# A change to a kernel

A Trainium2 kernel in raw Bass. Each change is traced through the code before it is run; then its result is given, and at the end why.

## The inputs

The reference program's inputs, by name, type and shape:

~~~text
L0_attn_x: float32 [2, 1024, 128]
L0_attn_qkv_w: float32 [384, 128]
L0_attn_qkv_b: float32 [384]
L0_attn_out_w: float32 [128, 128]
L0_attn_out_b: float32 [128]
L0_ffn_ln1_weight: float32 [128]
L0_ffn_ln1_bias: float32 [128]
L0_ffn_ln2_weight: float32 [128]
L0_ffn_ln2_bias: float32 [128]
L0_ffn_qkv_weight: float32 [256, 128]
L0_ffn_proj_weight: float32 [128, 128]
L0_ffn_router_weight: float32 [128, 8]
L0_ffn_moe_w1: float32 [8, 128, 512]
L0_ffn_moe_w2: float32 [8, 512, 128]
~~~

## The kernel

This version passes the check below. Parts that the changes do not touch are left out, as marked.

~~~python
from contextlib import ExitStack
import concourse.bass as bass
from concourse import mybir
F32 = mybir.dt.float32
BF16 = mybir.dt.bfloat16
U32 = mybir.dt.uint32
ALU = mybir.AluOpType
ACT = mybir.ActivationFunctionType
AX = mybir.AxisListType
P = 128
S = 2
N = 1024
D = 128
H = 16
DH = D // H
NB = N // P
NT = S * NB
HALF = N // 2
QUARTER = N // 4
RING = 3
TURN_COLS = 32
GROUP = 4
KEPT = 2 * GROUP
SCALE = float(DH) ** -0.5
PARTS = 3
PRODUCTS = PARTS * PARTS * DH
ROW_ALIBI = PRODUCTS
ROW_MAX = ROW_ALIBI + 3 * NB
K_MAX = ROW_MAX
K_EXP = ROW_MAX + PARTS
SLOTS = 4
SAVED = (48, 16, 16, 48)
FIRST = 4
PIECE_BANK = (6, 0, 1, 5, 1, 2, 7, 0)
V_BANK = (2, 7, 6, 0)
TURN_BANK = (4, 5, 3, 4)
W_BANK, LATE_BANK = 3, 1
TC = 4
CHUNKS = NT // TC
LAST = CHUNKS - 1
PER_S = CHUNKS // S
UNITS_C = H // 2
UNITS = CHUNKS * UNITS_C
PAIRS_C = UNITS_C // 2
PAIRS = CHUNKS * PAIRS_C
HALVES = 2 * UNITS
HALVES_C = 2 * UNITS_C
EXPERTS = 8
TOP = 2
CAP = 640
CT = CAP // P
F = 512
FT = F // P
KV = 8
QKV = 256
EPS = 1e-5
LAST_BANKS = (6, 7, 2, 3, 4)
XW = D + 2
TO = D
WEIGHT = D + 1
SMALL_DMAS = 9
WEIGHT_DMAS = 4
FILLS = EXPERTS + TOP * NT // 8
SCATTERS = 4
# ... lines 65 to 67 left out
STAGES = SCATTER3 + 1
ENTRIES = {PROJECT: 1, T1: 1, QKV_MM: 2, ATT_T: 1, PROJECT2: 1, T2: 1, LOGITS: 1, RANK: 1}
AT = (
# ... lines 71 to 77 left out
TAIL = ([(stage, LAST - 1) for stage in range(T2, ROUTE_B + 1)]
# ... lines 79 to 82 left out
def hooks(half):
    for c in range(LAST):
        for stage in range(STAGES):
            if AT[c // PER_S].get(stage, HALVES) == half - HALVES_C * (c + 1):
                yield stage, c
def ring_places():
# ... lines 89 to 98 left out
    for stage, c in TAIL:
        if stage in ENTRIES:
            late[stage, c] = n
            n += ENTRIES[stage]
    return exps, late
EXP_PLACE, LATE_PLACE = ring_places()
def head_of(m, e):
    u = m % UNITS_C
    return 4 * (u // 2) + 2 * e + u % 2
def loads_by(m):
    return sum(5 + 5 * (k == 0) + (k % UNITS_C < SLOTS) for k in range(m % SLOTS, m + 1, SLOTS))
def body(nc, t):
    with ExitStack() as ctx:
        def sb(name, shape, dt=F32):
            return ctx.enter_context(nc.sbuf_tensor(name, shape, dt))
        def sem(name):
            return ctx.enter_context(nc.semaphore(name))
        ps = ctx.enter_context(nc.psum_tensor("ps", [P, 8, 512], F32))
# ... lines 117 to 121 left out
        before, ones = sb("before", [P, P], BF16), sb("ones", [P, P], BF16)
# ... lines 123 to 129 left out
        bias_qk, bias_q_scaled = sb("bias_qk", [P, 2]), sb("bias_q_scaled", [P, 1])
        parts = sb("parts", [P, 4, PARTS, 512], BF16)
        v_all = sb("v_all", [P, S * H, NB, DH])
        q_stacks = sb("q_stacks", [K_EXP, SLOTS, N], BF16)
# ... lines 134 to 142 left out
        qkv = sb("qkv", [P, NT, QKV])
        x_t = qkv[:, 0:8, :].rearrange("p a n -> p (a n)")
        proj = qkv[:, 8:12, :].rearrange("p (b a) n -> p b (a n)", b=2)
        rest = qkv[:, 12:16, :].rearrange("p (b a) n -> p b (a n)", b=2)
        got = qkv
        heads = sb("heads", [P, 2, 2, 2, QUARTER])
        proj_rest = heads[:].rearrange("p b q k n -> p (b q) (k n)")
        turned = sb("turned", [P, 2, TC * P])
        moved = sb("moved", [P, 2, TC * P])
# ... lines 152 to 187 left out
        w_turned, w_kept = sem("w_turned"), sem("w_kept")
        x_turned, x_kept = sem("x_turned"), [sem(f"x_kept{g}") for g in range(NT // 4)]
        ld_columns, bq_ready, b_added = sem("ld_columns"), sem("bq_ready"), sem("b_added")
        qk_ready, qf_ready, q1_ready, r1_ready, q2_ready, q3_ready = (
            sem("qk_ready"), sem("qf_ready"), sem("q1_ready"), sem("r1_ready"), sem("q2_ready"), sem("q3_ready"))
        rest_left, rest_middle, rest_low = sem("rest_left"), sem("rest_middle"), sem("rest_low")
        rest_saved, first_loaded = sem("rest_saved"), sem("first_loaded")
        parts_saved = [sem(f"parts_saved{b}") for b in range(4)]
        v_ready, v_kept, v_zeros, v_ones = sem("v_ready"), sem("v_kept"), sem("v_zeros"), sem("v_ones")
        loaded = [sem(f"loaded{k}") for k in range(SLOTS)]
# ... lines 198 to 200 left out
        mx_full, mx_used = sem("mx_full"), sem("mx_used")
# ... lines 202 to 224 left out
        h_full, h_kept = sem("h_full"), sem("h_kept")
        y_full, y_kept = sem("y_full"), sem("y_kept")
        tile_full, tile_kept = sem("tile_full"), sem("tile_kept")
        y_sent = [sem(f"y_sent{u}") for u in range(2)]
        fetched = [sem(f"fetched{g}") for g in range(CHUNKS)]
        normed, written = sem("normed"), sem("written")
        q_dram, k_dram, out_dram, max_dram = t["q_dram"], t["k_dram"], t["out_dram"], t["max_dram"]
        xd, yt = t["xd"], t["yt"]
        E_ = EXPERTS
        block = ctx.enter_context(nc.Block())
        def tiles(c):
            return range(TC * c, TC * (c + 1))
        def chunk(c):
            return slice(TC * c, TC * (c + 1))
        def max_pair(k):
            first_bank = RING + 2 * (k % 2)
            return ps[:, first_bank:first_bank + 2, :]
        ps_o = ps[:, 7, 0:QUARTER]
        def turn_of(m):
            return m // SLOTS + 1
        def piece(y):
            s, k = y // 4, y % 4
            return s, (0, 1, 1, 0)[k], (0, 0, 1, 1)[k]
        def first_copies(y, e):
            c, half = piece(y)[1:]
            rows = slice(DH * head_of(0, e), DH * head_of(0, e) + DH)
            for i in range(PARTS):
                to = slice(PARTS * DH * i, PARTS * DH * (i + 1))
                if c == 0:
                    yield (q_stacks[to, 0, HALF * e:HALF * (e + 1)],
                           parts[rows, y, i, :].unsqueeze(1).broadcast_to([DH, PARTS, HALF]))
                else:
                    yield k_stacks[to, 0, e, HALF * half:HALF * (half + 1)], parts[rows, y, :, :]
        def each_expert(eng, body):
            body(0, 0)
            with eng.Fori(0, (E_ - 4) // 2) as turn:
                for u in (1, 2):
                    body(turn * 2 + u, u % 2)
            for e in range(E_ - 3, E_):
                body(e, e % 2)
        def has(e, ahead):
            return not isinstance(e, int) or e + ahead < E_
        @block.sync
        def _(sp):
            for g in range(NT // 4):
                s, blk = 4 * g // NB, 4 * g % NB
                sp.dma_start(x_tok[:, 4 * g:4 * g + 4, :], t["x"][s, blk * P:(blk + 4) * P, :].rearrange(
# ... lines 272 to 277 left out
            sp.dma_start(bias_all[:].rearrange("p h c d -> p (h c d)"),
                         t["qkv_b"].partition_broadcast(P)).then_inc(ld_bias, 16)
            def save(y):
                s, c, half = piece(y)
                cols = slice(half * 512, (half + 1) * 512)
                if c == 0:
                    for b, ready in enumerate((q1_ready, q2_ready, q3_ready)):
                        sp.wait_ge(ready, y + 1)
                        sp.dma_start(q_dram[s, :, b, :, cols], parts[:, y % 4, b, :]).then_inc(parts_saved[y % 4], 16)
                else:
                    sp.wait_ge(q3_ready, y + 1)
                    sp.dma_start(k_dram[s, :, :, :, cols].rearrange("h d p n -> (h d) p n"),
                                 parts[:, y % 4, :, :]).then_inc(parts_saved[y % 4], 16)
            def first_stack(y):
                sp.wait_ge(q3_ready, y + 1)
                for out, src in first_copies(y, 0):
                    sp.dma_start(out, src).then_inc(loaded[0], 16)
            def load_tables(m):
                slot, half, h = m % SLOTS, (m // UNITS_C) % 2, head_of(m, 0)
                sp.dma_start(k_stacks[ROW_ALIBI:ROW_MAX, slot, :, :],
                             t["c_alibi_k"][h:h + 3:2].rearrange("e r n -> r e n")).then_inc(loaded[slot], 16)
                if m % UNITS_C < SLOTS:
                    sp.dma_start(q_stacks[ROW_ALIBI:ROW_MAX, slot, :].rearrange("r (e n) -> r e n", e=2),
                                 t["c_alibi_q"][:, HALF * half:HALF * (half + 1)].unsqueeze(1).broadcast_to(
                                     [ROW_MAX - ROW_ALIBI, 2, HALF])).then_inc(loaded[slot], 16)
            def load_parts(m):
                slot, s, half = m % SLOTS, m // (2 * UNITS_C), (m // UNITS_C) % 2
                for e in range(2):
                    h = head_of(m, e)
                    sp.dma_start(q_stacks[0:PRODUCTS, slot, HALF * e:HALF * (e + 1)],
                                 q_dram[s, h, :, :, HALF * half:HALF * (half + 1)].rearrange(
                                     "p d n -> (p d) n").unsqueeze(1).broadcast_to([PARTS * DH, PARTS, HALF])
                                 ).then_inc(loaded[slot], 16)
                    sp.dma_start(k_stacks[0:PRODUCTS, slot, e, :],
                                 k_dram[s, h].rearrange("d p n -> (d p) n").unsqueeze(0).broadcast_to(
                                     [PARTS, PARTS * DH, N])).then_inc(loaded[slot], 16)
            def load_max(m):
                b = m % 2
                sp.wait_ge(max_swapped, m + 1)
                sp.dma_start(max_dram[b], max_turned[:, b, :]).then_inc(max_saved[b], 16)
                sp.wait_ge(max_saved[b], 16 * (m // 2) + 16)
                sp.dma_start(q_stacks[ROW_MAX:K_EXP, m % SLOTS, :].rearrange("a (i b r) -> a i b r", i=NB, b=4),
                             max_dram[b].rearrange("(b a i) r -> a i b r", b=4, a=4)[0:PARTS]
                             ).then_inc(max_loaded[m % SLOTS], 16)
            def send_out(p):
                sp.wait_ge(o_kept, p + 1)
                sp.dma_start(out_dram[p].rearrange("r a n -> a r n"), out_t[:, p % 2, :]).then_inc(out_sent[p % 2], 16)
            def load_heads(c, first, last):
                for p in range(max(PAIRS_C * c + last - 2, 0), PAIRS_C * c + last):
                    sp.wait_ge(out_sent[p % 2], 16 * (p // 2 + 1))
                rows = slice(P // PAIRS_C * first, P // PAIRS_C * last)
                sp.dma_start(heads[rows, c % 2].rearrange("p q k n -> p (q k n)"),
                             out_dram[PAIRS_C * c + first:PAIRS_C * c + last].rearrange(
                                 "p r (e a) n -> (p r e) (a n)", e=2)).then_inc(heads_loaded, 16)
            for m in range(3):
                load_tables(m)
            for y in range(3):
                first_stack(y)
                save(y)
            for b in range(3):
                sp.wait_ge(parts_saved[b], SAVED[b])
            load_parts(1)
            save(3)
            load_parts(2)
            load_max(0)
            for m in range(UNITS):
                if m % UNITS_C == 1 and m > UNITS_C:
                    load_heads(m // UNITS_C - 1, 0, PAIRS_C)
                if m + 3 < UNITS:
                    if m > 0:
                        sp.wait_ge(ring_full, EXP_PLACE[m - 1, NB - 1, 1] + 1)
                    if m + 3 == UNITS_C:
                        sp.wait_ge(parts_saved[3], SAVED[3])
                    if m + 3 == PER_S * UNITS_C:
                        sp.wait_ge(rest_saved, sum(SAVED))
                    load_tables(m + 3)
                    load_parts(m + 3)
                if m + 1 < UNITS:
                    load_max(m + 1)
                if m % 2 == 0 and m >= 2:
                    send_out(m // 2 - 1)
            load_heads(LAST, 0, PAIRS_C - 1)
            send_out(PAIRS - 1)
            load_heads(LAST, PAIRS_C - 1, PAIRS_C)
            def load_w(e, u):
                one = bass.ds(e, 1)
                sp.dma_start(w1[u][:], t["w1"][one].rearrange("o h f -> (o h) f")).then_inc(w_loaded[u], 16)
                sp.dma_start(w2[u][:], t["w2"][one].rearrange("o (a p) h -> p (o a) h", p=P)).then_inc(w_loaded[u], 16)
            def load_x(e, u):
                sp.dma_start(x_in[u], xd.rearrange("(e a p) w -> e p a w", a=CT, p=P)[bass.ds(e, 1)]
                             .rearrange("o p a w -> (o p) a w")).then_inc(x_loaded[u], 16)
            sp.wait_ge(scattered, 16 * TOP * NT)
            load_x(0, 0)
            load_x(1, 1)
            def body(e, u):
                if has(e, 2):
                    sp.wait_ge(e_kept, e + 1)
                    load_x(e + 2, u)
                    sp.wait_ge(y_full, e + 1)
                    load_w(e + 2, u)
# ... lines 378 to 390 left out
        def _(pool):
            pool.dma_start(distance[:], t["c_distance"]).then_inc(ld_const, 16)
            pool.dma_start(slope_eye[:, 0:4, :], t["c_slope_eye"][0:4].rearrange("h p n -> p h n")).then_inc(ld_const, 16)
            pool.dma_start(k_stacks[ROW_MAX:K_EXP, :, :, :].rearrange("r k e n -> r (k e) n"),
                           t["c_minus"].unsqueeze(1).broadcast_to([PARTS, 2 * SLOTS, N])).then_inc(ld_const, 16)
            pool.dma_start(wo_nat[:], t["out_w"]).then_inc(late_w, 16)
            pool.dma_start(wq_nat[:], t["qkv_w2"].rearrange("(a p) d -> p a d", p=P)).then_inc(late_w, 16)
            pool.dma_start(wp_nat[:], t["proj_w"]).then_inc(late_w, 16)
            pool.memset(v_unit[:], 0.0).then_inc(v_zeros, 1)
            pool.memset(max_parts[:], 0.0).then_inc(v_zeros, 1)
            pool.memset(no_bits[:], 0.0).then_inc(v_zeros, 1)
            pool.wait_ge(v_zeros, 3)
            for k in range(SLOTS):
                r = k % 2
                pool.memset(v_unit[:, k, :, :, 16 + DH * r:16 + DH * (r + 1)], 1.0).then_inc(v_ones, 1)
            pool.wait_ge(v_ones, SLOTS)
            pool.wait_ge(late_w, 48)
            pool.tensor_copy(wo_order[:].rearrange("p (g r e) -> p g r e", g=PAIRS_C, e=2),
                             wo_nat[:].rearrange("p (g e r) -> p g r e", g=PAIRS_C, e=2)).then_inc(wo_ordered, 1)
            for y in range(3):
                pool.wait_ge(q3_ready, y + 1)
                for out, src in first_copies(y, 1):
                    pool.dma_start(out, src).then_inc(first_loaded, 16)
            def split_rest(y):
                s, c, half = piece(y)
                k, b = y - FIRST, y % 4
                cols = slice(half * 512, (half + 1) * 512)
                pool.wait_ge(q1_ready, y + 1)
                if k == 0:
                    pool.wait_ge(q3_ready, FIRST)
                pool.tensor_tensor(rest[:, y % 2, :], proj_rest[:, k, :], parts[:, b, 0, :],
                                   ALU.subtract).then_inc(rest_left, 1)
                pool.wait_ge(rest_left, k + 1)
                pool.tensor_copy(parts[:, b, 1, :], rest[:, y % 2, :]).then_inc(rest_middle, 1)
                pool.wait_ge(rest_middle, k + 1)
                pool.tensor_tensor(parts[:, b, 2, :], rest[:, y % 2, :], parts[:, b, 1, :],
                                   ALU.subtract).then_inc(rest_low, 1)
                pool.wait_ge(rest_low, k + 1)
                if c == 0:
                    for i in range(PARTS):
                        pool.dma_start(q_dram[s, :, i, :, cols], parts[:, b, i, :]).then_inc(rest_saved, 16)
                else:
                    pool.dma_start(k_dram[s, :, :, :, cols].rearrange("h d p n -> (h d) p n"),
                                   parts[:, b, :, :]).then_inc(rest_saved, 16)
            def copy_v(m):
                slot, r, first = m % SLOTS, m % 2, m // (2 * UNITS_C) * H + head_of(m, 0)
                pool.tensor_copy(v_unit[:, slot, :, :, DH * r:DH * (r + 1)],
                                 v_all[:, first:first + 3:2, :, :].rearrange("p e j d -> p j e d")).then_inc(v_copied, 1)
            def split_max(m):
                b = m % 2
                src, rst, out = row_max[:, b, :], max_rest[:, b, :], max_parts[:, b, :]
                pool.wait_ge(mx_used, NB * m + NB)
                if m >= 2:
                    pool.wait_ge(max_swapped, m - 1)
                pool.tensor_tensor(out[:, 0:NB], src, no_bits[:], ALU.add).then_inc(split, 1)
                pool.wait_ge(split, 3 * m + 1)
                pool.tensor_tensor(rst, src, out[:, 0:NB], ALU.subtract).then_inc(split, 1)
                pool.wait_ge(split, 3 * m + 2)
                pool.tensor_tensor(out[:, NB:2 * NB], rst, no_bits[:], ALU.add).then_inc(split, 1)
                pool.wait_ge(split, 3 * m + 3)
                pool.tensor_tensor(out[:, 2 * NB:3 * NB], rst, out[:, NB:2 * NB], ALU.subtract).then_inc(max_split, 1)
            def fetch(m):
                if m < 2:
                    split_rest(6 + m)
                if m == 2:
                    pool.dma_start(out_b[:], t["out_b"].partition_broadcast(P)).then_inc(late_row, 16)
                if m == 4:
                    pool.wait_ge(late_row, 16)
                    pool.wait_ge(x_turned, NT // 4)
                    pool.tensor_tensor(x_tok[:], x_tok[:], out_b[:].unsqueeze(1).broadcast_to([P, NT, D]),
                                       ALU.add).then_inc(b_added, 1)
                if m == 0:
                    pool.memset(ones[:], 1.0)
                    pool.memset(minus_half[:], -0.5).then_inc(half_set, 1)
                    pool.memset(zeros[:], 0.0).then_inc(late_set, 1)
                    pool.memset(blank[:], 0.0).then_inc(late_set, 1)
                    pool.wait_ge(late_set, 2)
                    pool.memset(blank[:, :, TO:TO + 1], float(TOP * NT * P)).then_inc(late_set, 1)
                    with nc.allow_non_contiguous_dma(reason="one value per partition"):
                        for i, n in enumerate(("ln1_w", "ln1_b", "ln2_w", "ln2_b")):
                            pool.dma_start(ln[:, i:i + 1], t[n].rearrange("(d o) -> d o", o=1)).then_inc(small_loaded, 16)
                if m == 1:
                    pool.dma_start(router[:], t["router"]).then_inc(small_loaded, 16)
                    pool.dma_start(before[:], t["c_before"]).then_inc(small_loaded, 16)
                    pool.dma_start(expert_rank[:], t["c_experts"][0].partition_broadcast(P)).then_inc(small_loaded, 16)
                    pool.dma_start(expert_base[:], t["c_experts"][1].partition_broadcast(P)).then_inc(small_loaded, 16)
                    pool.dma_start(to_row[:], t["c_to_row"]).then_inc(small_loaded, 16)
                if m in (2, 3):
                    u = m - 2
                    pool.dma_start(w1[u][:], t["w1"][u]).then_inc(expert_w_loaded, 16)
                    pool.dma_start(w2[u][:], t["w2"][u].rearrange("(a p) h -> p a h", p=P)).then_inc(expert_w_loaded, 16)
                if m == 4:
                    pool.wait_ge(late_set, 3)
                if 4 <= m < 4 + EXPERTS:
                    e = m - 4
                    pool.dma_start(xd[e * CAP:(e + 1) * CAP, :].rearrange("(p a) w -> p (a w)", p=P),
                                   blank[:].rearrange("p a w -> p (a w)")).then_inc(filled, 16)
                i, rows = m - 4 - EXPERTS, 8 * P
                if 0 <= i < TOP * NT * P // rows:
                    pool.dma_start(yt[i * rows:(i + 1) * rows, :].rearrange("(p a) d -> p (a d)", p=P),
                                   zeros[:]).then_inc(filled, 16)
                if m == UNITS_C:
                    pool.wait_ge(small_loaded, 16 * SMALL_DMAS)
                    for k in range(TOP):
                        pool.tensor_copy(row_of[k][:, :, TO], to_row[:, k, :]).then_inc(rows_ready, 1)
            def inverse_root(i, src, c):
                pool.wait_ge(var_ready[src], c + 1)
                if c == 0:
                    pool.wait_ge(half_set, 1)
                pool.tensor_scalar(var_eps[i][:, chunk(c)], mv[src][:, chunk(c), 1], EPS, None,
                                   ALU.add).then_inc(var_raised[i], 1)
                pool.wait_ge(var_raised[i], c + 1)
                pool.tensor_tensor(rstd[i][:, chunk(c)], var_eps[i][:, chunk(c)], minus_half[:],
                                   ALU.pow).then_inc(rstd_ready[i], 1)
            def root_of_normed(c):
                mine = (slice(None), chunk(c))
                for k in range(2):
                    pool.wait_ge(rstd_ready[0] if k == 0 else unit_var, c + 1)
                    pool.tensor_tensor(normed_var[mine], mv[0][:, chunk(c), 1] if k == 0 else normed_var[mine],
                                       rstd[0][mine], ALU.mult).then_inc(unit_var if k == 0 else normed_var_ready, 1)
                pool.wait_ge(normed_var_ready, c + 1)
                pool.tensor_scalar(var_eps[1][mine], normed_var[mine], EPS, None, ALU.add).then_inc(var_raised[1], 1)
                pool.wait_ge(var_raised[1], c + 1)
                pool.tensor_tensor(rstd[1][mine], var_eps[1][mine], minus_half[:], ALU.pow).then_inc(rstd_ready[1], 1)
# ... lines 515 to 549 left out
                    pool.wait_ge(x2_ready, c + 1)
                    pool.tensor_copy(row_of[1][:, chunk(c), 0:D], row_of[0][:, chunk(c), 0:D]).then_inc(rows_ready, 1)
                    pool.wait_ge(hid2_ready, c + 1)
                    pool.tensor_tensor(x_tok[:, chunk(c), :].rearrange("p a d -> p (a d)"),
                                       x_tok[:, chunk(c), :].rearrange("p a d -> p (a d)"),
                                       hid[:, b].rearrange("p a d -> p (a d)"), ALU.add).then_inc(base_ready, 1)
                if SCATTER0 <= stage <= SCATTER3:
                    if stage == SCATTER0:
                        if c == 0:
                            pool.wait_ge(filled, 16 * FILLS)
                        pool.wait_ge(rows_ready, TOP + c + 1)
                        pool.wait_ge(slots_ready, c + 1)
                    first = (stage - SCATTER0) * TOP * TC // SCATTERS
                    for i in range(first, first + TOP * TC // SCATTERS):
                        k, j = i // TC, i % TC
                        pool.indirect_dma_start(
                            out=xd, out_offset=bass.IndirectOffsetOnAxis(ap=slot_u[c][:, k, j:j + 1], axis=0),
                            in_=row_of[k][:, TC * c + j, :], in_offset=None, bounds_check=E_ * CAP - 1,
                            oob_is_err=False).then_inc(scattered, 16)
            pool.wait_ge(v_kept, 2)
            copy_v(0)
            copy_v(1)
            copy_v(2)
            split_rest(4)
            pool.dma_start(slope_eye[:, 4:H, :], t["c_slope_eye"][4:H].rearrange("h p n -> p h n")).then_inc(ld_slopes, 16)
            split_max(0)
            split_rest(5)
            split_max(1)
            for m in range(UNITS):
                for stage, c in hooks(2 * m):
                    late(stage, c)
                if m + 3 < UNITS:
                    if m > 0:
                        pool.wait_ge(pv_done, NB * m)
                    copy_v(m + 3)
                fetch(m)
                for stage, c in hooks(2 * m + 1):
                    late(stage, c)
                if m + 2 < UNITS:
                    split_max(m + 2)
            for stage, c in TAIL:
                late(stage, c)
            def body(e, u):
                for a in range(CT):
                    if e == E_ - 1:
                        pool.wait_ge(tile_kept, a + 1)
                    elif a == 0:
                        pool.wait_ge(y_kept, e + 1)
                    pool.indirect_dma_start(
                        out=yt, out_offset=bass.IndirectOffsetOnAxis(ap=y_to[u][:, a:a + 1], axis=0),
                        in_=y_out[u][:, a, :], in_offset=None, bounds_check=TOP * NT * P - 1,
                        oob_is_err=False).then_inc(y_sent[u], 16)
# ... lines 602 to 606 left out
        def _(pe):
            def turn_tokens(g):
                pe.wait_ge(ld_x[g], 16)
                for j in range(4):
                    mm = pe.transpose(ps[:, TURN_BANK[g], j * P:(j + 1) * P], x_tok[:, 4 * g + j, :], ident[:])
                mm.then_inc(x_turned, 1)
            def project(y):
                s, c, half = piece(y)
                g = s * 2 + half
                pe.matmul(ps[:, PIECE_BANK[y], :], w_t[:, c, :], x_t[:, g * 512:(g + 1) * 512],
                          start=True, stop=True).then_inc(qk_ready, 1)
            def project_v(g):
                for j in range(4):
                    tile = 4 * g + j
                    mm = pe.matmul(ps[:, V_BANK[g], j * P:(j + 1) * P], x_t[:, tile * P:(tile + 1) * P], w_t[:, 2, :],
                                   start=True, stop=True)
                mm.then_inc(v_ready, 1)
            pe.wait_ge(ld_w, 32)
            for a in range(3):
                mm = pe.transpose(ps[:, W_BANK, a * P:(a + 1) * P], w_nat[:, a, :], ident[:])
            mm.then_inc(w_turned, 1)
            turn_tokens(0)
            turn_tokens(1)
            pe.wait_ge(w_kept, 3)
            pe.wait_ge(x_kept[0], 1)
            project(0)
            project(1)
            pe.wait_ge(x_kept[1], 1)
            project(2)
            project_v(0)
            project_v(1)
            turn_tokens(2)
            turn_tokens(3)
            project(3)
            pe.wait_ge(qf_ready, 2)
            pe.wait_ge(x_kept[2], 1)
            project_v(2)
            pe.wait_ge(x_kept[3], 1)
            project_v(3)
            def first_work(i):
                if i in (1, 2, 3, 4):
                    y = FIRST + i - 1
                    if y == 4:
                        pe.wait_ge(qf_ready, 3)
                    if y in (5, 6, 7):
                        pe.wait_ge(v_kept, (1, 2, 4)[y - 5])
                    project(y)
                if i == 5:
                    pe.wait_ge(late_w, 48)
                    pe.wait_ge(wo_ordered, 1)
                    pe.wait_ge(qf_ready, 5)
                    pe.transpose(ps[:, LATE_BANK, 0:P], wo_order[:], ident[:])
                    for a in range(2):
                        pe.transpose(ps[:, LATE_BANK, (1 + a) * P:(2 + a) * P], wq_nat[:, a, :], ident[:])
                    pe.transpose(ps[:, LATE_BANK, 3 * P:4 * P], wp_nat[:], ident[:]).then_inc(late_turned, 1)
            def scores(out, lhs, rhs, m, e, blk, on_diagonal):
                mm = pe.matmul(out, lhs, rhs, start=True, stop=not on_diagonal)
                if on_diagonal:
                    a = P * (blk % 4)
                    mm = pe.matmul(out[:, a:a + P], slope_eye[:, head_of(m, e), :], distance[:], start=False, stop=True)
                return mm
            def max_half(m, i, h):
                k, slot, e = NB * m + i, m % SLOTS, i // 4
                if h == 0 and k >= 2:
                    pe.wait_ge(mx_used, k - 1)
                mm = scores(max_pair(k)[:, h, :], q_stacks[0:K_MAX, slot, P * i:P * (i + 1)],
                            k_stacks[0:K_MAX, slot, e, HALF * h:HALF * (h + 1)], m, e, i, (m // UNITS_C) % 2 == h)
                if h == 1:
                    mm.then_inc(mx_full, 1)
            def ring_bank(n):
                if n >= RING:
                    pe.wait_ge(ring_read, n - RING + 1)
                return ps[:, n % RING, :]
            def exp_half(m, j, e):
                slot = m % SLOTS
                scores(ring_bank(EXP_PLACE[m, j, e]), k_stacks[0:K_EXP, slot, e, P * j:P * (j + 1)],
                       q_stacks[0:K_EXP, slot, HALF * e:HALF * (e + 1)], m, e, j,
                       (m // UNITS_C) % 2 == j // 4).then_inc(ring_full, 1)
# ... lines 685 to 697 left out
            def late(stage, c):
                if stage not in ENTRIES:
                    return
                b, n = c % 2, LATE_PLACE[stage, c]
                if stage == PROJECT:
# ... lines 703 to 721 left out
                if stage == ATT_T:
                    if c < PER_S:
                        mm = pe.matmul(ring_bank(n), wv_t[:], turned[:, b, :], start=True, stop=True)
                    else:
                        pe.wait_ge(att_ready, c - PER_S + 1)
                        out = ring_bank(n)
# ... lines 728 to 759 left out
            pe.wait_ge(ld_const, 16 * 3)
            pe.wait_ge(x_kept[3], 1)
            for m in range(2):
                pe.wait_ge(loaded[m], 16 * loads_by(m))
                for i in range(NB):
                    if m == 0 and i == GROUP:
                        pe.wait_ge(first_loaded, 16 * 3 * PARTS)
                    if m == 0 and i == 1:
                        pe.wait_ge(qf_ready, 4)
# ... lines 769 to 797 left out
            def turn_x(e, u):
                pe.wait_ge(x_loaded[u], (e // 2 + 1) * 16 if isinstance(e, int) else (e - u) * 8 + 16)
                if not (isinstance(e, int) and e < 1):
                    pe.wait_ge(e_kept, e)
                for a in range(CT):
                    mm = pe.transpose(ps[:, a // 4, (a % 4) * P:(a % 4 + 1) * P], x_in[u][:, a, 0:D], ident[:])
                mm.then_inc(e_turned, 1)
            def up(e, u):
                pe.wait_ge(e_kept, e + 1)
                if not (isinstance(e, int) and e < 2):
                    pe.wait_ge(w_loaded[u], e // 2 * 32 if isinstance(e, int) else (e - u) * 16)
                for f in range(FT):
                    if not (isinstance(e, int) and e == 0 and f < 2):
                        pe.wait_ge(h_kept, e * FT + (f - 1))
                    for h in range(2):
                        mm = pe.matmul(ps[:, 2 + 2 * (f % 2) + h, 0:CAP // 2], w1[u][:, f * P:(f + 1) * P],
                                       x_in_t[u][:, h * CAP // 2:(h + 1) * CAP // 2], start=True, stop=True)
                    mm.then_inc(h_full, 1)
            def down(e, u):
                if not (isinstance(e, int) and e < 1):
                    pe.wait_ge(y_kept, e)
                for f in range(FT):
                    pe.wait_ge(h_kept, e * FT + (f + 1))
                    for a in range(CT):
                        mm = pe.matmul(ps[:, 6 + a // 4, (a % 4) * P:(a % 4 + 1) * P],
                                       act_t[u][:, f, a * P:(a + 1) * P], w2[u][:, f, :],
                                       start=(f == 0 and a % 4 == 0), stop=(f == FT - 1 and a in (3, CT - 1)))
                mm.then_inc(y_full, 1)
# ... lines 826 to 829 left out
            def down_last(e, u):
                pe.wait_ge(h_kept, e * FT + FT)
                pe.wait_ge(y_kept, e)
                for a in range(CT):
                    for f in range(FT):
                        mm = pe.matmul(ps[:, LAST_BANKS[a], 0:P], act_t[u][:, f, a * P:(a + 1) * P], w2[u][:, f, :],
                                       start=(f == 0), stop=(f == FT - 1))
                    mm.then_inc(tile_full, 1)
            def body(e, u):
                if has(e, 1):
                    turn_x(e + 1, 1 - u)
                if isinstance(e, int) and e == E_ - 1:
                    down_last(e, u)
                    return
                down(e, u)
                if has(e, 1):
                    up(e + 1, 1 - u)
            each_expert(pe, body)
        @block.scalar
        def _(act):
            act.dma_start(ident[:], t["c_ident"]).then_inc(ld_w, 16)
            act.dma_start(w_nat[:], t["qkv_w"].rearrange("(a p) d -> p a d", p=P)).then_inc(ld_w, 16)
            act.wait_ge(x_turned, 1)
            act.copy(x_t[:, 0:512], ps[:, TURN_BANK[0], :]).then_inc(x_kept[0], 1)
            def project(y):
                c, b = piece(y)[1], y % 2
                out = proj[:, b, :] if y < FIRST else proj_rest[:, y - FIRST, :]
                act.wait_ge(qk_ready, y + 1)
                if 2 <= y < FIRST:
                    act.wait_ge(r1_ready, y - 1)
                act.activation(out, ps[:, PIECE_BANK[y], :], ACT.Identity,
                               bias=(bias_q_scaled[:, 0:1] if c == 0 else bias_qk[:, 1:2]),
                               scale=(SCALE if c == 0 else 1.0)).then_inc(qf_ready, 1)
                act.wait_ge(qf_ready, y + 1)
                if y >= 4:
                    act.wait_ge(parts_saved[y % 4], SAVED[y % 4])
                act.copy(parts[:, y % 4, 0, :], out).then_inc(q1_ready, 1)
            def second_part(y):
                act.wait_ge(r1_ready, y + 1)
                act.copy(parts[:, y % 4, 1, :], rest[:, y % 2, :]).then_inc(q2_ready, 1)
            act.wait_ge(bq_ready, 1)
            project(0)
            project(1)
            second_part(0)
            project(2)
            second_part(1)
            second_part(2)
            project(3)
            second_part(3)
            act.wait_ge(loaded[0], 16 * loads_by(0))
            act.wait_ge(first_loaded, 16 * 3 * PARTS)
            for y in range(FIRST, 8):
                project(y)
            act.wait_ge(late_turned, 1)
            act.copy(wo_t[:], ps[:, LATE_BANK, 0:P]).then_inc(late_kept, 1)
            act.copy(wq_t[:], ps[:, LATE_BANK, P:3 * P]).then_inc(late_kept, 1)
            act.copy(wp_t[:], ps[:, LATE_BANK, 3 * P:4 * P]).then_inc(late_kept, 1)
            for r in range(2):
                act.copy(wv_t[:].rearrange("p (g r d) -> p g r d", g=KV, r=2)[:, :, r],
                         ps[:, LATE_BANK, P:3 * P].rearrange("p (g c) -> p g c", g=KV)[:, :, 24:32]
                         ).then_inc(late_kept, 1)
            def exponent(m, j, e):
                n, k = EXP_PLACE[m, j, e], NB * m + j
                act.wait_ge(ring_full, n + 1)
                if e == 0 and k >= KEPT:
                    act.wait_ge(pv_done, k - KEPT + 1)
                act.activation(probs[:, k % KEPT, HALF * e:HALF * (e + 1)], ps[:, n % RING, :],
                               ACT.Exp).then_inc(ring_read, 1)
            def keep_out(p):
                act.wait_ge(pv_done, NB * (2 * p + 2))
                if p >= 2:
                    act.wait_ge(out_sent[p % 2], 16 * (p // 2))
                act.copy(out_t[:, p % 2, :], ps_o).then_inc(o_kept, 1)
            def late(stage, c):
                b = c % 2
# ... lines 905 to 916 left out
                if stage not in ENTRIES:
                    return
                n = LATE_PLACE[stage, c]
                act.wait_ge(ring_full, n + 1)
                bank = ps[:, n % RING, :]
                if stage in (PROJECT, PROJECT2):
                    act.copy(moved[:, b, :], bank).then_inc(ring_read, 1)
                if stage == T1:
                    if c == 0:
# ... lines 926 to 928 left out
                if stage == QKV_MM:
                    for h in range(2):
                        act.wait_ge(ring_full, n + h + 1)
                        act.copy(qkv[:, TC * c + 2 * h:TC * c + 2 * h + 2, :].rearrange("p b n -> p (b n)"),
                                 ps[:, (n + h) % RING, :]).then_inc(ring_read, 1)
                if stage == ATT_T:
                    act.copy(turned[:, b, :], bank).then_inc(ring_read, 1)
                if stage == T2:
                    act.activation(turned[:, b, :], bank, ACT.Identity, bias=ln[:, 3:4],
                                   scale=ln[:, 2:3]).then_inc(ring_read, 1)
                if stage == LOGITS:
                    act.copy(logit_in[:].rearrange("p a e -> p (a e)"), bank[:, 0:TC * EXPERTS]).then_inc(ring_read, 1)
                if stage == RANK:
                    act.copy(rank[:], bank[:, 0:TC * EXPERTS]).then_inc(ring_read, 1)
            for m in range(UNITS):
                for j in range(NB):
# ... lines 945 to 954 left out
            def body(e, u):
                for f in range(FT):
                    act.wait_ge(h_full, e * FT + (f + 1))
                    if not (isinstance(e, int) and e < 2) and f == 0:
                        act.wait_ge(y_full, e - 1)
                    act.activation(act_t[u][:, f, :].rearrange("p (h n) -> p h n", h=2),
                                   ps[:, 2 + 2 * (f % 2):4 + 2 * (f % 2), 0:CAP // 2],
                                   ACT.Gelu).then_inc(h_kept, 1)
# ... lines 963 to 974 left out
        def _(dve):
            dve.wait_ge(w_turned, 1)
            for c in range(3):
                dve.tensor_copy(w_t[:, c, :].rearrange("p (h d) -> p h d", h=H),
                                ps[:, W_BANK, 0:3 * D].rearrange("p (h c d) -> p c h d", h=H, c=3)[:, c]
                                ).then_inc(w_kept, 1)
            def keep_turned(g):
                dve.wait_ge(x_turned, g + 1)
                dve.tensor_copy(x_t[:, g * 512:(g + 1) * 512], ps[:, TURN_BANK[g], :]).then_inc(x_kept[g], 1)
            keep_turned(1)
            dve.wait_ge(ld_columns, 32)
            dve.tensor_scalar(bias_q_scaled[:], bias_qk[:, 0:1], SCALE, None, ALU.mult).then_inc(bq_ready, 1)
            def third_part(y):
                dve.wait_ge(q2_ready, y + 1)
                dve.wait_ge(r1_ready, y + 1)
                dve.tensor_tensor(parts[:, y % 4, 2, :], rest[:, y % 2, :], parts[:, y % 4, 1, :],
                                  ALU.subtract).then_inc(q3_ready, 1)
            def second_left(y):
                dve.wait_ge(q1_ready, y + 1)
                if y >= 2:
                    dve.wait_ge(q3_ready, y - 1)
                dve.tensor_tensor(rest[:, y % 2, :], proj[:, y % 2, :], parts[:, y % 4, 0, :],
                                  ALU.subtract).then_inc(r1_ready, 1)
            def keep_v(g):
                s, blk = g // 2, 4 * (g % 2)
                dve.wait_ge(v_ready, g + 1)
                for a in range(4):
                    last = dve.tensor_tensor(
                        v_all[:, s * H:(s + 1) * H, blk + a, :],
                        ps[:, V_BANK[g], a * P:(a + 1) * P].rearrange("p (h d) -> p h d", h=H),
                        bias_all[:, :, 2, :], ALU.add)
                last.then_inc(v_kept, 1)
            for y in range(3):
                second_left(y)
                if y >= 1:
                    third_part(y - 1)
            third_part(2)
            keep_turned(2)
            dve.wait_ge(ld_bias, 16)
            keep_v(0)
            keep_turned(3)
            second_left(3)
            keep_v(1)
            third_part(3)
            keep_v(2)
            keep_v(3)
            def reduce_row(m, i):
                k = NB * m + i
                dve.wait_ge(mx_full, k + 1)
                dve.tensor_reduce(row_max[:, m % 2, i:i + 1], max_pair(k).rearrange("p a n -> p (a n)"),
                                  AX.X, ALU.max).then_inc(mx_used, 1)
            def swap_max(m):
                b = m % 2
                dve.wait_ge(max_split, m + 1)
                if m >= 2:
                    dve.wait_ge(max_saved[b], 16 * (m // 2))
                dve.transpose(max_turned[:, b, :], max_parts[:, b, :]).then_inc(max_swapped, 1)
            n = [0]
            def done(ins):
                n[0] += 1
                ins.then_inc(chain, 1)
                dve.wait_ge(chain, n[0])
            def norm_stats(i, src, c):
                for j in range(TC):
                    last = dve.bn_stats(stats[:, j, :], src[:, j, :])
                done(last)
                for j, a in enumerate(tiles(c)):
                    last = dve.bn_aggr(mv[i][:, a, :], stats[:, j, :])
                last.then_inc(var_ready[i], 1)
            def head_cols(first_tile, lo):
                return qkv[:, first_tile:first_tile + TC, :].rearrange("p b (g c) -> p b g c", g=KV)[:, :, :, lo:lo + DH]
            def query_head(a, pos, r):
                return a[:, :, pos, :].rearrange("p b (g r d) -> p b r g d", g=KV, r=2)[:, :, r]
            def top_one(k, left):
                bc = lambda a: a[:].unsqueeze(2).broadcast_to([P, TC, EXPERTS])
                order = expert_rank[:].rearrange("p (a e) -> p a e", e=EXPERTS)
                done(dve.tensor_reduce(top[k][:], left[:], AX.X, ALU.max))
                done(dve.tensor_tensor(cand[:], left[:], bc(top[k]), ALU.is_equal))
                done(dve.tensor_tensor(cand[:], cand[:], order, ALU.mult))
                done(dve.tensor_reduce(best[:], cand[:], AX.X, ALU.max))
                done(dve.tensor_tensor(hot[k], order, bc(best), ALU.is_equal))
# ... lines 1056 to 1165 left out
            def keep_x(e, u):
                dve.wait_ge(e_turned, e + 1)
                if not (isinstance(e, int) and e < 2):
                    dve.wait_ge(h_full, e * FT - FT)
                    dve.wait_ge(y_kept, e - 1)
                dve.tensor_copy(columns[u][:], x_in[u][:, :, TO:XW])
                dve.tensor_scalar(x_in_t[u], ps[:, 0:2, :].rearrange("p a n -> p (a n)")[:, 0:CAP],
                                  ln[:, 2:3], ln[:, 3:4], ALU.mult, ALU.add).then_inc(e_kept, 1)
            def keep_y(e, u):
                dve.wait_ge(y_full, e + 1)
                if not (isinstance(e, int) and e < 2):
                    dve.wait_ge(y_sent[u], (e - u) * (16 * CT // 2))
                dve.wait_ge(e_kept, e + 1)
                dve.tensor_copy(y_to[u][:], columns[u][:, :, 0])
                for a in range(CT):
                    last = dve.tensor_scalar(y_out[u][:, a, :], ps[:, 6 + a // 4, (a % 4) * P:(a % 4 + 1) * P],
                                             columns[u][:, a, 1:2], None, ALU.mult)
                last.then_inc(y_kept, 1)
# ... lines 1184 to 1216 left out
def constants():
    import numpy as np
    def bf16_bits(a):
        return (np.asarray(a, np.float32).view(np.uint32) >> 16).astype(np.uint16)
    n = np.arange(N)
    lo, hi = n % P, n // P * P
# ... lines 1223 to 1229 left out
    distance = -np.abs(np.arange(P)[:, None] - np.arange(P)[None, :])
    rows, cols = np.arange(P)[:, None], np.arange(P)[None, :]
    experts_ = np.arange(EXPERTS)
    return {
        "c_ident": eye.astype(np.float32),
        "c_alibi_q": bf16_bits(alibi_q),
        "c_alibi_k": bf16_bits(alibi_k),
        "c_minus": bf16_bits(-np.ones((PARTS, N))),
        "c_slope_eye": bf16_bits(slope[:, None, None] * eye[None]),
        "c_distance": bf16_bits(distance),
        "c_before": bf16_bits(rows < cols),
        "c_experts": np.stack([np.tile(EXPERTS - experts_, TC),
                               np.tile(CAP * experts_ - EXPERTS * CAP, TC)]).astype(np.float32),
# ... lines 1243 to 1245 left out
def program(nc, t):
    t["q_dram"] = nc.dram_tensor("q_dram", [S, H, PARTS, DH, N], BF16).ap()
    t["k_dram"] = nc.dram_tensor("k_dram", [S, H, DH, PARTS, N], BF16).ap()
    t["out_dram"] = nc.dram_tensor("out_dram", [PAIRS, 2 * DH, 8, QUARTER], F32).ap()
    t["max_dram"] = nc.dram_tensor("max_dram", [2, P, TURN_COLS], BF16).ap()
    t["xd"] = nc.dram_tensor("xd", [EXPERTS * CAP, XW], F32).ap()
    t["yt"] = nc.dram_tensor("yt", [TOP * NT * P, D], F32).ap()
    body(nc, t)
NAMES = {
# ... lines 1255 to 1259 left out
def kernel(**inputs):
# ... lines 1261 to 1266 left out
    for short, value in {**named, **constants()}.items():
        a = _np.ascontiguousarray(value)
        arrays[f"in_{short}"] = a
        ap = nc.dram_tensor(f"in_{short}", a.shape, mybir.dt.from_np(a.dtype), kind="ExternalInput").ap()
        t[short] = ap.bitcast(BF16) if a.dtype == _np.uint16 else ap
    t["out"] = nc.dram_tensor("out_0", [S, N, D], F32, kind="ExternalOutput").ap()
    program(nc, t)
    return _run(nc, [arrays], core_ids=[0]).results[0]["out_0"]
~~~

## The check

Each version is built for the chip and then run in the instruction-level simulator with its race detector on. The run must end, and the outputs must be finite and agree with the reference within bounds. A version can fail by a data race, a semaphore race, a deadlock, NaN or inf, wrong values, a read of memory that it has not written, or a refusal by the build. The simulator fills memory that was never written with NaN and refuses most reads of bytes that still belong to an earlier tile. The race detector takes semaphore waits and drains, with what follows from them, as order. Queue order serves between TensorE's matmuls and transposes, except in the row-tile case below; on another engine it does not order a compute instruction's write after an earlier compute instruction's read, whatever the distance. It also counts as data races, when nothing orders them, two engines on one PSUM bank and 32-partition quadrant, reads included; two matmuls from different row tiles of one tiling mode into one bank and quadrant; and two Pool instructions in which different Q7 cores both read or both write the same 16 partitions, the cores being counted from each operand's start partition. A wait on an engine's compute instruction covers its earlier compute instructions. Most reads of SBUF or PSUM bytes last written under another tensor's name are refused, padding included.

## Change 1, to the kernel above

~~~diff
--- before.py
+++ after.py
@@ -30,7 +30,7 @@
 K_EXP = ROW_MAX + PARTS
 SLOTS = 4
 SAVED = (48, 16, 16, 48)
-FIRST = 4
+FIRST = 3
 PIECE_BANK = (6, 0, 1, 5, 1, 2, 7, 0)
 V_BANK = (2, 7, 6, 0)
 TURN_BANK = (4, 5, 3, 4)
@@ -245,6 +245,8 @@
         def piece(y):
             s, k = y // 4, y % 4
             return s, (0, 1, 1, 0)[k], (0, 0, 1, 1)[k]
+        def late_piece(y):
+            return proj[:, 1, :] if y == FIRST else proj_rest[:, y - FIRST - 1, :]
         def first_copies(y, e):
             c, half = piece(y)[1:]
             rows = slice(DH * head_of(0, e), DH * head_of(0, e) + DH)
@@ -337,7 +339,6 @@
             for b in range(3):
                 sp.wait_ge(parts_saved[b], SAVED[b])
             load_parts(1)
-            save(3)
             load_parts(2)
             load_max(0)
             for m in range(UNITS):
@@ -349,7 +350,7 @@
                     if m + 3 == UNITS_C:
                         sp.wait_ge(parts_saved[3], SAVED[3])
                     if m + 3 == PER_S * UNITS_C:
-                        sp.wait_ge(rest_saved, sum(SAVED))
+                        sp.wait_ge(rest_saved, 16 * sum(1 if piece(y)[1] else PARTS for y in range(4, 8)))
                     load_tables(m + 3)
                     load_parts(m + 3)
                 if m + 1 < UNITS:
@@ -418,7 +419,7 @@
                 pool.wait_ge(q1_ready, y + 1)
                 if k == 0:
                     pool.wait_ge(q3_ready, FIRST)
-                pool.tensor_tensor(rest[:, y % 2, :], proj_rest[:, k, :], parts[:, b, 0, :],
+                pool.tensor_tensor(rest[:, y % 2, :], late_piece(y), parts[:, b, 0, :],
                                    ALU.subtract).then_inc(rest_left, 1)
                 pool.wait_ge(rest_left, k + 1)
                 pool.tensor_copy(parts[:, b, 1, :], rest[:, y % 2, :]).then_inc(rest_middle, 1)
@@ -426,12 +427,13 @@
                 pool.tensor_tensor(parts[:, b, 2, :], rest[:, y % 2, :], parts[:, b, 1, :],
                                    ALU.subtract).then_inc(rest_low, 1)
                 pool.wait_ge(rest_low, k + 1)
+                saved = parts_saved[b] if y == FIRST else rest_saved
                 if c == 0:
                     for i in range(PARTS):
-                        pool.dma_start(q_dram[s, :, i, :, cols], parts[:, b, i, :]).then_inc(rest_saved, 16)
+                        pool.dma_start(q_dram[s, :, i, :, cols], parts[:, b, i, :]).then_inc(saved, 16)
                 else:
                     pool.dma_start(k_dram[s, :, :, :, cols].rearrange("h d p n -> (h d) p n"),
-                                   parts[:, b, :, :]).then_inc(rest_saved, 16)
+                                   parts[:, b, :, :]).then_inc(saved, 16)
             def copy_v(m):
                 slot, r, first = m % SLOTS, m % 2, m // (2 * UNITS_C) * H + head_of(m, 0)
                 pool.tensor_copy(v_unit[:, slot, :, :, DH * r:DH * (r + 1)],
@@ -450,8 +452,8 @@
                 pool.wait_ge(split, 3 * m + 3)
                 pool.tensor_tensor(out[:, 2 * NB:3 * NB], rst, out[:, NB:2 * NB], ALU.subtract).then_inc(max_split, 1)
             def fetch(m):
-                if m < 2:
-                    split_rest(6 + m)
+                if m < 3:
+                    split_rest(5 + m)
                 if m == 2:
                     pool.dma_start(out_b[:], t["out_b"].partition_broadcast(P)).then_inc(late_row, 16)
                 if m == 4:
@@ -570,10 +572,10 @@
             copy_v(0)
             copy_v(1)
             copy_v(2)
-            split_rest(4)
+            split_rest(3)
             pool.dma_start(slope_eye[:, 4:H, :], t["c_slope_eye"][4:H].rearrange("h p n -> p h n")).then_inc(ld_slopes, 16)
             split_max(0)
-            split_rest(5)
+            split_rest(4)
             split_max(1)
             for m in range(UNITS):
                 for stage, c in hooks(2 * m):
@@ -645,7 +647,7 @@
             project_v(3)
             def first_work(i):
                 if i in (1, 2, 3, 4):
-                    y = FIRST + i - 1
+                    y = FIRST + i
                     if y == 4:
                         pe.wait_ge(qf_ready, 3)
                     if y in (5, 6, 7):
@@ -853,9 +855,9 @@
             act.copy(x_t[:, 0:512], ps[:, TURN_BANK[0], :]).then_inc(x_kept[0], 1)
             def project(y):
                 c, b = piece(y)[1], y % 2
-                out = proj[:, b, :] if y < FIRST else proj_rest[:, y - FIRST, :]
+                out = late_piece(y) if y >= FIRST else proj[:, b, :]
                 act.wait_ge(qk_ready, y + 1)
-                if 2 <= y < FIRST:
+                if y in (2, 3):
                     act.wait_ge(r1_ready, y - 1)
                 act.activation(out, ps[:, PIECE_BANK[y], :], ACT.Identity,
                                bias=(bias_q_scaled[:, 0:1] if c == 0 else bias_qk[:, 1:2]),
@@ -874,11 +876,13 @@
             project(2)
             second_part(1)
             second_part(2)
+            for g in range(2, 4):
+                act.wait_ge(x_turned, g + 1)
+                act.copy(x_t[:, g * 512:(g + 1) * 512], ps[:, TURN_BANK[g], :]).then_inc(x_kept[g], 1)
             project(3)
-            second_part(3)
             act.wait_ge(loaded[0], 16 * loads_by(0))
             act.wait_ge(first_loaded, 16 * 3 * PARTS)
-            for y in range(FIRST, 8):
+            for y in range(4, 8):
                 project(y)
             act.wait_ge(late_turned, 1)
             act.copy(wo_t[:], ps[:, LATE_BANK, 0:P]).then_inc(late_kept, 1)
@@ -1004,20 +1008,14 @@
                         ps[:, V_BANK[g], a * P:(a + 1) * P].rearrange("p (h d) -> p h d", h=H),
                         bias_all[:, :, 2, :], ALU.add)
                 last.then_inc(v_kept, 1)
-            for y in range(3):
+            for y in range(FIRST):
                 second_left(y)
                 if y >= 1:
                     third_part(y - 1)
-            third_part(2)
-            keep_turned(2)
+            third_part(FIRST - 1)
             dve.wait_ge(ld_bias, 16)
-            keep_v(0)
-            keep_turned(3)
-            second_left(3)
-            keep_v(1)
-            third_part(3)
-            keep_v(2)
-            keep_v(3)
+            for g in range(4):
+                keep_v(g)
             def reduce_row(m, i):
                 k = NB * m + i
                 dve.wait_ge(mx_full, k + 1)
~~~

### Trace

1. The hunks, in order.
 - `FIRST` goes from 4 to 3.
 - New `late_piece(y)`: `proj[:, 1, :]` for y=3, `proj_rest[:, y - 4, :]` for y=4..7.
 - SP loses `save(3)`; its `rest_saved` total is respelled.
 - Pool `split_rest` reads `late_piece(y)`; for y=3 its DMAs increment `parts_saved[3]`.
 - `fetch` runs `split_rest(5 + m)` for m<3; the prologue calls become 3 and 4.
 - PE `first_work` uses `FIRST + i`.
 - ACT `project` uses `late_piece` and `y in (2, 3)`.
 - ACT gains the copies of `x_t` groups 2 and 3 from PSUM banks 3 and 4, loses `second_part(3)`, and loops over 4..7.
 - DVE loses `keep_turned(2)`, `keep_turned(3)`, `second_left(3)` and `third_part(3)`; the four `keep_v` now run in a row.

2. Index counts. `first_work` i=1..4 gives y=4..7, as before. `late_piece` uses `proj_rest` slots 0..3 for y=4..7, the same slots as the old `y - FIRST`. The four slots fit `heads` viewed as (b q)=4 by (k n)=512. The DVE loop `range(FIRST)` covers y=0,1,2, and `third_part(FIRST - 1)` is `third_part(2)`. Nothing shifts by one.

3. Save totals. For y=4..7 the c values are 0,1,1,0, so there are 3+1+1+3=8 DMAs and 128 counts. `sum(SAVED)` is also 128. Piece 3 has c=0, so three DMAs add 48 to `parts_saved[3]`, and `SAVED[3]` is 48. SP no longer increments that semaphore, so Pool is the only source. All its waits ask for the full 48, which is what the Trainium skill's DMA page requires before data counts as landed.

4. Does Pool's `split_rest(3)` read finished data? ACT `project(3)` writes `proj[:, 1, :]`, waits `qf_ready` 4, then copies to `parts[:, 3, 0, :]` with `q1_ready` reaching 4. Pool waits `q1_ready` 4, which covers both writes. Its output `rest[:, 1, :]` was last used for y=1, by ACT `second_part(1)` and DVE `third_part(1)`. With k=0 Pool waits `q3_ready` 3; `third_part(2)` waited `q2_ready` 3, so every ACT and DVE read of both `rest` halves is finished. y=4 then uses `rest[:, 0, :]` under the same cover.

5. Pool's own chain. k runs 0,1,2,3,4 for y=3..7, so `rest_left`, `rest_middle` and `rest_low` are waited at 1..5, in call order 3, 4, 5, 6, 7. Writing `rest[:, 1, :]` for y=5 comes after `rest_low` 1 and 2. The operands are full-height SBUF tensors, with no PSUM on Pool. The three y=3 DMAs go out after `rest_low` 1, when all three parts are complete.

6. Reuse of `parts[:, 3]`. ACT `project(7)` waits `parts_saved[3]` 48 before its copy; Pool's y=7 writes follow `q1_ready` 8. For y=4..6 the waits on `parts_saved[0..2]` still come from SP `save(0..2)`, and the first-stack reads are covered by `loaded[0]` at 16*11 and `first_loaded` at 144. All of these are reached before `project(4)`.

7. Reuse of `proj[:, 1, :]`. ACT's write for y=3 waits `r1_ready` 2. `second_left(1)` waited `q1_ready` 2, so ACT's own earlier read for y=1 is ordered too. The same bytes are later `qkv` tiles 10 and 11, written by ACT in `QKV_MM`. Pool's y=3 read precedes the `parts_saved[3]` count that ACT waited for in `project(7)`. That closes the new reader.

8. The moved PSUM copies. PE writes bank 3 in `turn_tokens(2)` after `w_kept` 3 and bank 4 in `turn_tokens(3)` after `x_kept[0]`. ACT waits `x_turned` 3 and 4. The next PE writer of banks 3 and 4 is `max_half` k=0, after `pe.wait_ge(x_kept[3], 1)`; a wait on ACT's fourth group covers the third. `project_v(2)` and `project_v(3)` wait `x_kept[2]` and `x_kept[3]`, so `x_t` is filled before use, and y=4..7 follow on the same queue.

9. What did PE learn from the old DVE `x_kept[3]` that ACT's no longer says? It covered `keep_v(0)` and `third_part(2)`. Bank 2 is reused by `project(5)` after `v_kept` 1, bank 7 by `project(6)` after `v_kept` 2, bank 0 by `project(7)` after `v_kept` 4. Bank 5 is guarded by `qf_ready` 4 at i=1. Bank 6 holds `project_v(2)`, read by `keep_v(2)`, and is written by `max_half` k=1; no printed wait names `v_kept` 3 there. The old `x_kept[3]` did not cover `keep_v(2)` either, since it came earlier in DVE order, so that guard does not rest on a removed line. The deciding lines 769 to 797 are left out, and nothing is charged to them.

10. Can the start deadlock? PE issues the turns of groups 2 and 3 and `project(3)` before waiting for ACT's new copies. ACT reaches the copies after `second_part(2)`, which needs `r1_ready` 3, which DVE gives with `q1_ready` 3 and `q3_ready` 1. Then `project(3)` needs `qk_ready` 4, already issued. DVE `keep_v(2)` and `keep_v(3)` need `v_ready` 3 and 4, which PE gives after ACT's copies; DVE gives ACT nothing further before that. Pool needs `v_kept` 2, from `project_v(1)`, then `split_rest(3)`. ACT's `project(7)` wait on `parts_saved[3]` is therefore met. `split_rest(4)`, now after `split_max(0)`, needs `q1_ready` 5, from PE's `first_work(1)` and ACT, neither of which needs `split_max(1)`.

11. Semaphores now ending lower: `r1_ready`, `q2_ready` and `q3_ready` stop at 3. Printed waits ask at most 3: `second_part` and `third_part` to y=2, `save` to y=2, Pool's first copies to 3, `split_rest` 3, and `project` at 2. No printed wait asks for 4.

12. Later users. SP reads piece 3 from `q_dram` first for m=8, after `parts_saved[3]` 48 at loop m=5; units 1..7 use half 0 only of `q_dram`, and need only pieces y=0..2. Units from 16 wait for `rest_saved` 128 at loop m=13; Pool's y=7 DMAs are issued in fetch(2), well before. `load_heads(0)` at m=9 overwrites `proj_rest` slots 0 and 1. SP has by then passed `max_swapped` 10 in `load_max(9)`, which needs Pool's `split_max(9)`, after fetch(7); all Pool reads of `proj_rest` are done. In a middle trip such as m=2, `copy_v(5)` waits `pv_done` 16 and fetch(2) finds `q1_ready` 8 already met, since ACT finishes all projects before its exponents.

13. Weighing. Counts agree, each removed block takes its matching waits with it, and the start has no cycle. The riskiest new access is Pool's read of `proj[:, 1, :]` with its write of `rest[:, 1, :]`; `pool.wait_ge(q1_ready, y + 1)` and `pool.wait_ge(q3_ready, FIRST)` close it, and `parts_saved[3]` closes the reuse. The remaining doubt is a wait inside the omitted PE lines. The forecast is a pass.

Verdict before the run: it passes the check (chance of passing: 88 in 100).

### Result

The version passed the check.

## Why change 1 passed

A near version failed with a data race:

~~~text
PsumBankConflict: PSUM bank conflict (core 0): DVE READ(ps) and the earlier PE WRITE(ps) both use PSUM bank 5, partitions 0-31, and nothing orders them: the earlier instruction is PE instruction #46 and engine DVE is only synchronized with PE instructions through #45.
Prior Instruction I-1445 :  PE Matmult out=[dt.float32@ps_set+2560:[[4096, 128], [1, 512]]] in=[dt.float32@qkv_set+512:[[4096, 128], [1, 512]], dt.float32@w_t_set:[[384, 128], [1, 128]]] start_tensor_calc=True stop_tensor_calc=True tile_size=(128, 128) tile_position=(0, 0)  update:S[qk_ready]++1
[cut]
~~~

From that version to this one:

~~~diff
--- before.py
+++ after.py
@@ -648,5 +648,5 @@
             def first_work(i):
                 if i in (1, 2, 3, 4):
-                    y = FIRST + i - 1
+                    y = FIRST + i
                     if y == 4:
                         pe.wait_ge(qf_ready, 3)
~~~

The place most easily broken is the piece number in `first_work`. The change lowers `FIRST` to 3 while `project(3)` still runs in PE's prologue. `y = FIRST + i` gives pieces 4 to 7 for `i` 1 to 4, so the first late matmul goes to bank 1.

The near version kept `y = FIRST + i - 1`. Its `i = 1` issues `project(3)` a second time. The message shows that matmul: offset 2560 is 5*512, bank 5 (`PIECE_BANK[3]`), and `qkv_set+512` is `x_t` group 1.

`max_pair(1)` is banks 5 and 6, so the DVE read is likely `reduce_row(0, 1)`. The printed prologue holds 39 PE operations, and rows 0 and 1 add three each, ending at 45. That fits "synchronized with PE instructions through #45", the `mx_full` wait at 2. The repeated matmul would be #46, likely, since the line calling `first_work` is left out.

The deciding rule is in the check, the message and the Trainium skill's PSUM page: two engines may not use one bank and quadrant at once. The page adds that hardware raises an error rather than stalling. In the earlier kernel `FIRST = 4` made the same expression start at 4. The near version's shifted pieces would also give wrong values, likely; the message does not show this.

The trace in hindsight. The forecast was right. Step 2 decided the tied risk with "`first_work` i=1..4 gives y=4..7, as before", though it did not follow a repeated piece 3 into bank 5. Steps 4, 6, 7 and 8 close the new Pool read, the buffer reuse and the moved copies.

Step 6 is false in "All of these are reached before `project(4)`": `loaded[0]` and `first_loaded` are waited there, but the waits on `parts_saved[0]` to `parts_saved[2]` stand inside `project(4)` to `project(6)`, each before its copy. The cover still holds.

Step 9 left bank 6 open because lines 769 to 797 are omitted; the simulator found no conflict between `keep_v(2)` and `max_half` k=1 there, but the guarding line remains unseen.

To carry over. When a constant that splits a sequence between two stages moves, recompute every index built on it, and check that no piece is issued twice into a PSUM bank that another engine now reads.
